# A change to a kernel

A Trainium2 kernel in raw Bass. Each change is traced through the code before it is run; then its result is given, and at the end why.

## The inputs

From the reference program:

~~~python
kernel_name = 'mk_vit_tower_cls_d2_tok_img2048_r4_3a06da'
~~~

The reference program's inputs, by name, type and shape:

~~~text
x: float32 [32, 64, 64, 2]
cls_tok: float32 [1, 1, 512]
L0_tok_A: float32 [64, 64, 64, 2]
L0_tok_B: float32 [64, 64, 2]
L0_tok_log_dt: float32 [64, 1]
L0_attn_norm_w: float32 [512]
L0_attn_in_proj_w: float32 [2048, 512]
L0_attn_conv_w: float32 [1024, 1, 4]
L0_attn_conv_b: float32 [1024]
L0_attn_x_proj_w: float32 [33, 1024]
L0_attn_dt_w: float32 [1024, 1]
L0_attn_dt_b: float32 [1024]
L0_attn_A_log: float32 [1024, 16]
L0_attn_D_param: float32 [1024]
L0_attn_out_proj_w: float32 [512, 1024]
L0_ffn_router_w: float32 [32, 512]
L0_ffn_gate_w: float32 [32, 192, 512]
L0_ffn_up_w: float32 [32, 192, 512]
L0_ffn_down_w: float32 [32, 512, 192]
L1_attn_W_qkv: float32 [1536, 512]
L1_attn_W_o: float32 [512, 512]
L1_ffn_weight: float32 [512, 512]
L1_ffn_bias: float32 [512]
~~~

## The kernel

This version passes the check below. Parts that the changes do not touch are left out, as marked.

~~~python
from contextlib import ExitStack
import concourse.bass as bass
from concourse import mybir
F32 = mybir.dt.float32
ALU = mybir.AluOpType
ACT = mybir.ActivationFunctionType
AX = mybir.AxisListType
P = 128
HEADS = 64
NS = 64
BATCH = 32
TOK = HEADS + 1
T = BATCH * TOK
D = 512
FT = D // P
def ssm_kernels(nc, hT, ident, A_rows, A_cols, B_in, C_in, log_dt, cls_tok, slots_d, after):
# ... lines 17 to 20 left out
    with ExitStack() as ctx:
        def sb(name, shape):
            return ctx.enter_context(nc.sbuf_tensor(name, shape, F32))
        def sem(name):
            return ctx.enter_context(nc.semaphore(name))
# ... lines 26 to 46 left out
        zero = sb("a_zero", [P, 4, D])
        bank = [ctx.enter_context(nc.psum_tensor(f"a_bank{i}", [P, 512], F32)) for i in range(8)]
# ... lines 49 to 100 left out
        def _(act):
            act.wait_ge(small_in, 48)
            act.activation(dth[:, :], dth[:, :], ACT.Exp).then_inc(dt_ready, 1)
            def group(g):
                with act.Fori(0, NIT) as it:
                    for u in range(4):
                        act.wait_ge(x_done, (g * NIT + it) * 4 + u + 1)
                        act.activation(U[:, 4 * u:4 * u + 4, 0:P], bank[4 + u % 2][:, :].rearrange("p (h n) -> p h n", h=4),
                                       ACT.Copy).then_inc(x_ready, 1)
                for s in range(STEPS):
                    m = 1 << s
                    for q in range(UQ):
                        act.wait_ge(uv_done, g * (UQ * STEPS) + s * UQ + q + 1)
                        got = bank[q % 4][:, :].rearrange("p (h n) -> p h n", h=2)
                        act.activation(U[:, 2 * q:2 * q + 2, 0:P], got[:, :, 0:P], ACT.Copy).then_inc(u_ready, 1)
                        act.activation(U[:, 2 * q:2 * q + 2, P + m:P + 2 * m], got[:, :, P:P + m],
                                       ACT.Copy).then_inc(u_ready, 1)
                hv = hT[:, :, :].rearrange("p j (c t) -> p j c t", t=TOK)
                for f in range(4):
                    act.wait_ge(k_done, g * 4 + f + 1)
                    act.activation(hv[:, :, :, bass.ds(g * GH + (1 + 4 * f), 4)],
                                   bank[f][:, :].rearrange("p (h j c) -> p j c h", h=4, j=FT), ACT.Copy).then_inc(k_ready, 1)
# ... lines 123 to 126 left out
        def _(pe):
            pe.wait_ge(setup, 5)
            def turn_sums(g):
                pe.wait_ge(prep, g * PREP + 6)
                pe.transpose(bank[6][0:2 * GH, 0:P], rs[:, :], ident[:, :]).then_inc(norms_t, 1)
# ... lines 132 to 200 left out
        def _(dve):
            dve.memset(signs[:, :], -1.0).then_inc(setup, 1)
            dve.memset(ones[:, :], 1.0).then_inc(setup, 1)
            dve.tensor_scalar(two_i[:, :], ident[:, :], 2.0, None, ALU.mult).then_inc(setup, 1)
# ... lines 205 to 216 left out
            hv = hT[:, :, :].rearrange("p j (c t) -> p j c t", t=TOK)
# ... lines 218 to 223 left out
            def prepare(g, step):
# ... lines 225 to 233 left out
                elif step == 2:
                    dve.wait_ge(prep, base + 1)
                    dve.tensor_tensor(AT[:, :, :], AT[:, :, :], heads(ident[:, :]), ALU.add).then_inc(prep, 1)
                elif step == 3:
                    dve.wait_ge(prep, base + 2)
                    dve.tensor_tensor(rawU[:, :, :], rawU[:, :, :], heads(ident[:, :]), ALU.add).then_inc(prep, 1)
                elif step == 4:
                    dve.wait_ge(prep, base + 4)
                    dve.tensor_reduce(rs[:, 0:GH], AT[:, :, :], AX.X, ALU.add, apply_absolute_value=True).then_inc(prep, 1)
                elif step == 5:
                    dve.tensor_reduce(rs[:, GH:2 * GH], rawU[:, :, :], AX.X, ALU.add, apply_absolute_value=True).then_inc(prep, 1)
                elif step == 6:
                    dve.wait_ge(norms_t, 2 * g + 1)
                    dve.tensor_reduce(m32[:, :], bank[6][0:2 * GH, 0:P], AX.X, ALU.max).then_inc(prep, 1)
                    dve.wait_ge(prep, base + 7)
                    dve.tensor_scalar(dg[:, :], ident[0:2 * GH, 0:2 * GH], m32[:, 0:1], None, ALU.mult).then_inc(prep, 1)
# ... lines 250 to 256 left out
            def group(g, last=False):
# ... lines 258 to 281 left out
                for M in (U, V):
                    dve.scalar_tensor_tensor(out=M[:, :, 0:P], in0=M[:, :, 0:P], scalar=2.0, in1=heads(ident[:, :]),
                                             op0=ALU.mult, op1=ALU.subtract).then_inc(g_ready, 1)
                for s in range(STEPS - 1):
                    for q in range(UQ):
                        dve.wait_ge(uv_done, g * (UQ * STEPS) + s * UQ + q + 1)
                        got = bank[4 + q % 4][:, :].rearrange("p (h n) -> p h n", h=2)
                        if s == 0:
                            dve.tensor_tensor(L[:, 2 * q:2 * q + 2, 0, :], got[:, :, P:P + BATCH],
                                              V[:, 2 * q:2 * q + 2, P:P + BATCH], ALU.add).then_inc(v_ready, 1)
# ... lines 292 to 307 left out
GB = 4
GT = GB * TOK
NG = BATCH // GB
DI = 2 * D
# ... lines 312 to 314 left out
KC = 4
EPS = 1e-5
MB = 2
MT = MB * TOK
# ... lines 319 to 326 left out
class MambaWeights:
    def __init__(self, nc, ctx):
        def sb(name, shape):
            return ctx.enter_context(nc.sbuf_tensor("m_" + name, shape, F32))
        self.w_in = sb("w_in", [P, FT, 2 * DI])
        self.w_out = sb("w_out", [P, ET, D])
# ... lines 333 to 338 left out
        self.Dp = sb("D", [P, ET])
        self.norm_w = sb("norm_w", [P, FT])
        self.loaded = ctx.enter_context(nc.semaphore("m_weights"))
# ... lines 342 to 347 left out
def mamba(nc, hT, ident, mean_w, xs_d, w):
# ... lines 349 to 352 left out
    with ExitStack() as ctx:
        def sb(name, shape):
            return ctx.enter_context(nc.sbuf_tensor("m_" + name, shape, F32))
        def sem(name):
            return ctx.enter_context(nc.semaphore("m_" + name))
        w_in, w_out, w_x, conv_w, conv_b = w.w_in, w.w_out, w.w_x, w.conv_w, w.conv_b
        dt_w, dt_b, A, Dp, norm_w, weights = w.dt_w, w.dt_b, w.A, w.Dp, w.norm_w, w.loaded
# ... lines 360 to 366 left out
        scale = sb("scale", [P, 2, MT])
        eps = sb("eps", [P, 2])
# ... lines 369 to 380 left out
        py = [ctx.enter_context(nc.psum_tensor(f"m_py{i}", [P, 512], F32)) for i in range(2)]
# ... lines 382 to 396 left out
        def images(ap):
            return ap.rearrange("p (b t) -> p b t", t=TOK)
# ... lines 399 to 418 left out
        def _(pe):
            def mean(q, bank):
                for k in range(FT):
                    mm = pe.matmul(py[bank][:, MT:2 * MT], mean_w[:, :], hT[:, k, bass.ds(q * MT, MT)], start=(k == 0), stop=(k == FT - 1))
                mm.then_inc(mean_done, 1)
            def var(q, bank):
                pe.wait_ge(sq_ready, q + 1)
                for k in range(FT):
                    mm = pe.matmul(py[bank][:, MT:2 * MT], mean_w[:, :], sq[:, k, :], start=(k == 0), stop=(k == FT - 1))
# ... lines 428 to 470 left out
            def turn(g, b, first=False, last=False, more=True):
                for u in range(NU):
# ... lines 473 to 482 left out
                    for n in range(HN):
                        mm = pe.matmul(py[k % 2][:, 0:MT], ident[:, :], hs[u % NB][:, n, :],
# ... lines 485 to 500 left out
            pe.wait_ge(weights, 16 * 10)
# ... lines 502 to 524 left out
        def _(act):
            act.wait_ge(weights, 16 * 10)
# ... lines 527 to 532 left out
            def log_var(q, first=False):
# ... lines 534 to 537 left out
                act.activation(scale[:, 0, :], variance[:, :], ACT.Ln, bias=eps[:, 0:1]).then_inc(ln_ready, 1)
                act.activation(scale[:, 1, :], variance[:, :], ACT.Ln, bias=eps[:, 1:2], scale=1.0 + EPS).then_inc(ln_ready, 1)
            def root(q):
                act.wait_ge(ln_ready, q * 2 + 2)
                act.activation(scale[:, :, :], scale[:, :, :], ACT.Exp, scale=-0.5).then_inc(scale_ready, 1)
            def tap_piece(q, b, j):
                act.wait_ge(in_done, q * 2 * NP + j + 1)
                for at, e in enumerate(PIECES[j]):
                    act.activation(xc[b][:, e, :], pw[j][:, at * MT:(at + 1) * MT], ACT.Identity, bias=conv_b[:, e:e + 1],
                                   scale=conv_w[:, e, KC - 1:KC]).then_inc(tap0, 1)
# ... lines 548 to 555 left out
            def take_xs(q, first=False):
# ... lines 557 to 560 left out
                act.activation(xs[:, :], pw[0][0:XP, 0:MT], ACT.Copy).then_inc(xs_ready, 1)
            def steps(q, b, first=False):
                act.wait_ge(s_done, q + 1)
                for e in range(ET):
                    act.activation(dt[b][:, e, :], pw[1][:, 0:MT], ACT.Identity, bias=dt_b[:, e:e + 1],
                                   scale=dt_w[:, e:e + 1]).then_inc(x_ready, 1)
# ... lines 567 to 571 left out
                act.activation(ex[:, :, :], ex[:, :, :], ACT.Exp, scale=-1.0).then_inc(ln_steps, 1)
# ... lines 573 to 577 left out
            def turn(g, b, first=False, last=False, more=True):
                act.wait_ge(dt_ready, g + 1)
                for u in range(NU):
# ... lines 581 to 585 left out
                    for n in range(HN):
                        at = k * ST + half * HN + n
                        act.activation(images(dA[u % NB][:, n, :])[:, :, 1:TOK], images(dt[b][:, k, :])[:, :, 1:TOK],
                                       ACT.Exp, scale=A[:, at:at + 1]).then_inc(dA_ready, 1)
# ... lines 590 to 605 left out
            for k in range(FT // 2, FT):
                act.activation(w_in[:, k, :], w_in[:, k, :], ACT.Identity, scale=norm_w[:, k:k + 1]).then_inc(scaled, 1)
# ... lines 608 to 625 left out
        def _(pool):
# ... lines 627 to 631 left out
            def residual(q, step):
                if step == 0:
                    pool.wait_ge(scale_ready, q + 1)
                    pool.tensor_tensor(sq[:, :, :], dev[:, :, :], scale[:, 0, :].unsqueeze(1).broadcast_to([P, FT, MT]),
                                       ALU.mult).then_inc(n_ready, 1)
                else:
                    here = hT[:, :, bass.ds(q * MT, MT)]
                    pool.wait_ge(n_ready, q + 1)
                    pool.tensor_tensor(here, here, sq[:, :, :], ALU.add).then_inc(n_added, 1)
            def log_step(q, b, step):
# ... lines 642 to 647 left out
                elif step == 2:
                    pool.wait_ge(log_steps, q * 3 + 2)
                    pool.tensor_tensor(lp[:, :, :], lp[:, :, :], e1[:, :, :], ALU.add).then_inc(log_steps, 1)
                else:
                    pool.wait_ge(log_steps, q * 3 + 3)
                    pool.tensor_tensor(dt[b][:, :, :], dt[b][:, :, :], lp[:, :, :], ALU.add).then_inc(dt_ready, 1)
# ... lines 654 to 678 left out
        def _(dve):
            dve.sem_inc(h_ready, 4)
            dve.memset(eps[:, 0:1], EPS).then_inc(zeros_set, 1)
            dve.memset(eps[:, 1:2], EPS * EPS).then_inc(zeros_set, 1)
            for i in range(NB):
                dve.memset(dA[i][:, :, :].rearrange("p n (b t) -> p n b t", t=TOK)[:, :, :, 0], 0.0).then_inc(zeros_set, 1)
# ... lines 685 to 696 left out
            def scale_x(q, b):
                dve.wait_ge(scale_ready, q + 1)
                dve.tensor_tensor(xg[b][:, :, :], dev[:, :, :], scale[:, 1, :].unsqueeze(1).broadcast_to([P, FT, MT]),
                                  ALU.mult).then_inc(xg_ready, 1)
            def conv_piece(q, b, j):
# ... lines 702 to 704 left out
                for s in range(1, KC):
                    for at, e in enumerate(PIECES[j]):
                        to = images(xc[b][:, e, :])[:, :, s:TOK]
                        if s > 1:
                            dve.wait_ge(taps, done + n * (s - 2) + at + 1)
                        dve.scalar_tensor_tensor(out=to, in0=images(pw[j][:, at * MT:(at + 1) * MT])[:, :, 0:TOK - s],
                                                 scalar=conv_w[:, e, KC - 1 - s:KC - s], in1=to,
                                                 op0=ALU.mult, op1=ALU.add).then_inc(conv_ready if s == KC - 1 else taps, 1)
# ... lines 713 to 724 left out
            def add_tiles(g, part):
# ... lines 726 to 730 left out
                dve.tensor_tensor(here, here, pw[2 - 2 * part][:, 0:n * MT].rearrange("p (j t) -> p j t", t=MT), ALU.add).then_inc(h_ready, 1)
            def turn(g, b, first=False, last=False, more=True):
                for u in range(NU):
# ... lines 734 to 750 left out
                    dve.tensor_tensor_scan(hs[u % NB][:, :, :].rearrange("p n t -> p (n t)"),
                                           dA[u % NB][:, :, :].rearrange("p n t -> p (n t)"), bu, 0.0,
                                           ALU.mult, ALU.add).then_inc(scanned, 1)
# ... lines 754 to 767 left out
            dve.wait_ge(weights, 16 * 10)
# ... lines 769 to 778 left out
            for k in range(ET):
                dve.tensor_scalar(skip[:, k, :], ident[:, :], Dp[:, k:k + 1], None, ALU.mult).then_inc(skip_set, 1)
# ... lines 781 to 795 left out
I = 192
TT = 104
NT = T // TT
CT = 4 * TT
# ... lines 800 to 804 left out
def route(nc, hT, ident, mean_w, router_d, tri_d, iota_e_d, iota_j_d, first_d, x_tok, weight, slot, tile_end, tile_slot, tile_need, pairs):
    with ExitStack() as ctx:
        def sb(name, shape, dt=F32):
            return ctx.enter_context(nc.sbuf_tensor("r_" + name, shape, dt))
        def pb(name):
            return ctx.enter_context(nc.psum_tensor("r_" + name, [P, 512], F32))
        def sem(name):
            return ctx.enter_context(nc.semaphore("r_" + name))
# ... lines 813 to 817 left out
        first = sb("first", [P, E, NT])
        eps = sb("eps", [P, 1])
        xl = [sb(f"xl{i}", [P, FT, CT]) for i in range(2)]
# ... lines 821 to 824 left out
        which = sb("which", [TT, NT, 8], mybir.dt.uint32)
# ... lines 826 to 845 left out
        lg_done, lg_ready, tr_done, tr_ready, eps_set = map(sem, ("lg_done", "lg_ready", "tr_done", "tr_ready", "eps_set"))
# ... lines 847 to 854 left out
        def _(pe):
            pe.wait_ge(loaded, 16 * 5)
            def mean(c):
                for k in range(FT):
                    mm = pe.matmul(bm[:, 0:CT], mean_w[:, :], hT[:, k, bass.ds(c * CT, CT)], start=(k == 0), stop=(k == FT - 1))
                mm.then_inc(mean_done, 1)
            def chunk(c, b, more=True):
                pe.wait_ge(sq_ready, c + 1)
                for k in range(FT):
                    mm = pe.matmul(bv[:, 0:CT], mean_w[:, :], sq[:, k, :], start=(k == 0), stop=(k == FT - 1))
# ... lines 865 to 869 left out
                for q in range(4):
                    for k in range(FT):
                        mm = pe.matmul(bl[0:TT, q * E:(q + 1) * E], xl[b][:, k, q * TT:(q + 1) * TT], router[:, k, :],
                                       start=(k == 0), stop=(k == FT - 1))
                mm.then_inc(lg_done, 1)
                for q in range(4):
                    pe.wait_ge(tr_ready, c * 4 + q + 1)
                    for k in range(FT):
                        mm = pe.transpose(bt[q][0:TT, k * P:(k + 1) * P], xl[b][:, k, q * TT:(q + 1) * TT], ident[:, :])
# ... lines 879 to 893 left out
        def _(act):
            act.sem_inc(tr_ready, 4)
            act.wait_ge(eps_set, 2)
            def square(c, b):
                act.wait_ge(dev_ready, c + 1)
                act.activation(sq[:, :, :], xl[b][:, :, :], ACT.Square).then_inc(sq_ready, 1)
            def chunk(c, b, more=True):
                act.wait_ge(var_done, c + 1)
                act.activation(rstd[:, :], bv[:, 0:CT], ACT.Sqrt, bias=eps[:, 0:1]).then_inc(sd_ready, 1)
                if more:
                    square(c + 1, 1 - b)
                for q in range(4):
                    act.wait_ge(tr_done, c * 4 + q + 1)
                    act.activation(x_tok[:, bass.ds(c * 4 + q, 1), :], bt[q][0:TT, :].unsqueeze(1), ACT.Copy).then_inc(tr_ready, 1)
# ... lines 908 to 915 left out
        def _(dve):
            dve.sem_inc(lg_ready, 1)
            dve.memset(eps[:, :], EPS).then_inc(eps_set, 1)
            dve.memset(ones[:, :], 1.0).then_inc(eps_set, 1)
            def deviations(c, b, first=False):
# ... lines 921 to 923 left out
                dve.tensor_tensor(xl[b][:, :, :], hT[:, :, bass.ds(c * CT, CT)], bm[:, 0:CT].unsqueeze(1).broadcast_to([P, FT, CT]),
                                  ALU.subtract).then_inc(dev_ready, 1)
            def chunk(c, b, more=True):
# ... lines 927 to 929 left out
                dve.tensor_tensor(xl[b][:, :, :], xl[b][:, :, :], rstd[:, :].unsqueeze(1).broadcast_to([P, FT, CT]),
# ... lines 931 to 957 left out
            dve.tensor_reduce(chosen[:, :, :], hot[:, :, :, :].rearrange("p n k e -> p n e k"), AX.X, ALU.add).then_inc(step, 1)
            dve.wait_ge(exp_ready, 1)
            dve.tensor_reduce(wsum[:, :], weight[:, :, :], AX.X, ALU.add).then_inc(step, 1)
# ... lines 961 to 970 left out
            dve.tensor_tensor_scan(upto[:, :, :].rearrange("p e n -> p (e n)"), first[:, :, :].rearrange("p e n -> p (e n)"),
                                   total[:, :, :].rearrange("p e n -> p (e n)"), 0.0, ALU.mult, ALU.add).then_inc(step, 1)
            dve.wait_ge(step, 9)
            dve.tensor_scalar(tiles[:, :], upto[:, :, NT - 1], 1.0 / P, (P - 1) / P - 0.5 + 0.5 / P, ALU.mult, ALU.add).then_inc(step, 1)
            dve.wait_ge(step, 10)
            dve.tensor_scalar(tiles[:, :], tiles[:, :], ROUND, -ROUND, ALU.add, ALU.add).then_inc(step, 1)
# ... lines 977 to 979 left out
            dve.tensor_tensor_scan(ends[:, :], first[:, 0, 1:2].broadcast_to([P, E]), tiles[:, :], 0.0, ALU.mult, ALU.add).then_inc(step, 1)
# ... lines 981 to 987 left out
            dve.tensor_tensor(offs[:, :, :], upto[0:TT, :, :], base[0:TT, :].unsqueeze(2).broadcast_to([TT, E, NT]), ALU.add).then_inc(step, 1)
            dve.wait_ge(step, 18)
            for half in range(2):
                n = slice(half * (NT // 2), (half + 1) * (NT // 2))
                dve.tensor_tensor(pos[:, n, :], offs[:, :, n].rearrange("p e n -> p n e"),
                                  bt[half][0:TT, 0:HALF].rearrange("p (n e) -> p n e", e=E), ALU.add).then_inc(step, 1)
# ... lines 994 to 997 left out
            dve.tensor_reduce(slotf[:, :, :], hot[:, :, :, :], AX.X, ALU.add).then_inc(step, 1)
# ... lines 999 to 1003 left out
            dve.tensor_reduce(te[:, :], cmp[:, :, :], AX.X, ALU.add).then_inc(step, 1)
# ... lines 1005 to 1007 left out
            dve.tensor_scalar(tq[:, :], te[:, :], 1.0 / RING, -(RING - 1) / (2 * RING), ALU.mult, ALU.add).then_inc(step, 1)
            dve.wait_ge(step, 30)
            dve.tensor_scalar(tq[:, :], tq[:, :], ROUND, -ROUND, ALU.add, ALU.add).then_inc(step, 1)
            dve.wait_ge(step, 31)
            dve.scalar_tensor_tensor(out=tile_slot[:, :], in0=tq[0:1, :], scalar=-float(RING), in1=te[0:1, :],
                                     op0=ALU.mult, op1=ALU.add).then_inc(step, 1)
            dve.tensor_scalar(half_tiles[:, :], ends[0:1, E - 1:E], 0.5, -0.75, ALU.mult, ALU.add).then_inc(step, 1)
            dve.wait_ge(step, 33)
            dve.tensor_scalar(pairs[:, :], half_tiles[:, :], ROUND, -ROUND, ALU.add, ALU.add).then_inc(step, 1)
            dve.tensor_scalar(tile_need[:, :], te[0:1, :], 1.0, 48.0, ALU.add, ALU.mult).then_inc(step, 1)
def experts(nc, ident, x_tok, slot, tile_end, tile_slot, tile_need, pairs, w_gu_d, w_d0_d, w_d1_d, slots_d):
    I2 = I - P
    with ExitStack() as ctx:
        def sb(name, shape):
            return ctx.enter_context(nc.sbuf_tensor("e_" + name, shape, F32))
        def pb(name):
            return ctx.enter_context(nc.psum_tensor("e_" + name, [P, 512], F32))
        def sem(name):
            return ctx.enter_context(nc.semaphore("e_" + name))
        w_gu = sb("w_gu", [P, RING * FT, 2 * I])
        w_d = sb("w_d", [P, RING * 2, D])
        x = [sb(f"x{i}", [P, D]) for i in range(2)]
# ... lines 1030 to 1033 left out
        y = [sb(f"y{i}", [P, D]) for i in range(2)]
# ... lines 1035 to 1037 left out
        pY = [pb(f"pY{i}") for i in range(2)]
# ... lines 1039 to 1076 left out
        def _(pe):
            def ring_of(j):
                return pe.value_load(tile_slot[0:1, bass.ds(j, 1)], min_val=0, max_val=RING - 1)
            def turn_x(j, r, pair):
                pe.wait_ge(x_in[r], pair * 16 + 16)
                for k in range(FT):
                    mm = pe.transpose(pX[r][:, k * P:(k + 1) * P], x[r][:, k * P:(k + 1) * P], ident[:, :])
# ... lines 1084 to 1093 left out
            def turn_h(j, r):
                pe.wait_ge(h_ready, j + 1)
                pe.transpose(pH[r][:, 0:P], h[r][:, 0:P], ident[:, :])
                pe.transpose(pH[r][0:I2, P:2 * P], h[r][:, P:I], ident[:, :]).then_inc(h_turned, 1)
            def down(j, r):
# ... lines 1099 to 1101 left out
                pe.matmul(pY[r][:, :], hTr[r][:, 0, :], w_d[:, bass.ds(ring * 2, 1), :], start=True, stop=False)
                pe.matmul(pY[r][:, :], hTr[r][0:I2, 1, :], w_d[0:I2, bass.ds(ring * 2 + 1, 1), :],
# ... lines 1104 to 1120 left out
        def _(act):
# ... lines 1122 to 1127 left out
            def store(j, r, pair):
                act.wait_ge(y_done, j + 1)
                act.wait_ge(y_out[r], pair * 16 + 16)
                act.activation(y[r][:, :], pY[r][:, :], ACT.Copy).then_inc(y_ready, 1)
# ... lines 1132 to 1143 left out
            for r in range(2):
                act.wait_ge(y_out[r], more * 16 + 32)
                act.activation(y[r][:, 0:1], y[r][:, 0:1], ACT.Copy)
# ... lines 1147 to 1171 left out
DH = D // AH
HQ = P // DH
EPS_W = 1e-10
def batch_of(q):
    def tiles_until(n):
        return -(-n * GT // TT)
    return list(range(tiles_until(q), tiles_until(q + 1))) if q < NG else []
def combine_attention_and_linear(nc, hT, ident, mean_w, weight, slot, y_d, w_qk_d, w_v_d, w_o_d, w_f_d, bias_d, cos_d, sin_d, out_d):
# ... lines 1180 to 1183 left out
    with ExitStack() as ctx:
        def sb(name, shape):
            return ctx.enter_context(nc.sbuf_tensor("t_" + name, shape, F32))
        def sem(name):
            return ctx.enter_context(nc.semaphore("t_" + name))
        w_qk = sb("w_qk", [P, FT, 2 * D])
        w_v = sb("w_v", [P, FT, D])
        w_o = sb("w_o", [P, FT, D])
        w_f = sb("w_f", [P, FT, D])
        w_t = sb("w_t", [P, FT, D])
        bias = sb("bias", [P, FT])
        cos = sb("cos", [P, GT])
        sin = sb("sin", [P, GT])
        absum = sb("absum", [P, 1])
        scale = sb("scale", [P, 2])
        mask = sb("mask", [TOK, HB * TOK])
        eps = sb("eps", [P, 1])
        xl = [sb(f"xl{i}", [P, FT, GT]) for i in range(2)]
        sq = [sb(f"sq{i}", [P, FT, GT]) for i in range(2)]
        rstd = [sb(f"rstd{i}", [P, GT]) for i in range(2)]
        raw = sb("raw", [P, 2 * FT, GT])
# ... lines 1205 to 1210 stand in the diff
        den = [sb(f"den{i}", [TOK, AH]) for i in range(2)]
        PT = [sb(f"PT{i}", [TOK, 8, TOK]) for i in range(2)]
        yT = sb("yT", [P, FT, GT])
        ho = sb("ho", [P, FT, GT])
        got = [ctx.enter_context(nc.sbuf_tensor(f"t_got{i}", [TT, D], F32)) for i in range(3 * TOPK)]
        acc = [ctx.enter_context(nc.sbuf_tensor(f"t_acc{i}", [TT, D], F32)) for i in range(3)]
        pS = ctx.enter_context(nc.psum_tensor("t_pS", [P, 3, 512], F32))
        pT = ctx.enter_context(nc.psum_tensor("t_pT", [P, 2, 512], F32))
# ... lines 1219 to 1230 stand in the diff
            sem, ("pt_done", "pt_ready", "y_done", "y_ready", "o_done", "h_ready", "f_done", "out_ready", "stored"))
        got_in = [sem(f"got_in{i}") for i in range(3 * TOPK)]
        taken, turned, added = map(sem, ("taken", "turned", "added"))
        block = ctx.enter_context(nc.Block())
        def place(c):
            batch = next(b for b in map(batch_of, range(NG)) if c in b)
            return batch.index(c)
        def users(c):
# ... lines 1239 to 1245 stand in the diff
            for g in range(NG):
                sp.wait_ge(out_ready, g * FT + FT)
                sp.dma_start(out_d[:, :, bass.ds(g * GT, GT)], ho[:, :, :]).then_inc(stored, 16)
            sp.wait_ge(stored, 16 * NG + 16)
        @block.gpsimd
        def _(pool):
            pool.memset(mask[:, :], 0.0).then_inc(mask_set, 1)
            pool.wait_ge(mask_set, 1)
            pool.affine_select(out=mask[:, :], in_=mask[:, :], compare_op=ALU.is_ge, fill=-3.0e38, base=0,
                               pattern=[[0, HB], [-1, TOK]], channel_multiplier=1).then_inc(mask_set, 1)
            pool.sem_inc(stored, 16)
            def gather(c):
                for k in range(TOPK):
                    at = place(c) * TOPK + k
                    if users(c):
                        pool.wait_ge(taken, users(c)[-1] * TOPK + k + 1)
                    pool.indirect_dma_start(got[at][:, :], None, y_d,
                                            bass.IndirectOffsetOnAxis(ap=slot[:, c, k:k + 1], axis=0)).then_inc(got_in[at], 16)
            def times_sin(q):
                pool.wait_ge(rot_steps, q * 2 + 2)
                pool.tensor_tensor(sh[:, :, :], sh[:, :, :], sin[:, :].unsqueeze(1).broadcast_to([P, 2 * FT, GT]),
                                   ALU.mult).then_inc(sin_ready, 1)
            def turn(g, last=False):
                for b in range(GB):
# ... lines 1270 to 1277 stand in the diff
                gather(c)
            times_sin(0)
            for c in batch_of(2):
                gather(c)
            for g in range(NG):
# ... lines 1283 to 1291 stand in the diff
                    mm = pe.transpose(pR[bank][:, k * TT:(k + 1) * TT], acc[place(c)][:, k * P:(k + 1) * P], ident[0:TT, 0:TT])
                mm.then_inc(turned, 1)
            def mean(n, q):
                for k in range(FT):
                    mm = pe.matmul(pR[1 - n][:, 0:GT], mean_w[:, :], hT[:, k, bass.ds(q * GT, GT)], start=(k == 0), stop=(k == FT - 1))
                mm.then_inc(mean_done[n], 1)
            def var(n, q):
                pe.wait_ge(sq_ready[n], q + 1)
                for k in range(FT):
                    mm = pe.matmul(pR[1 - n][:, 0:GT], mean_w[:, :], sq[n][:, k, :], start=(k == 0), stop=(k == FT - 1))
                mm.then_inc(var_done[n], 1)
            def project(bank, w, m, x, done):
                for k in range(FT):
                    mm = pe.matmul(pR[bank][:, 0:GT], w[:, k, m * P:(m + 1) * P], x[:, k, :], start=(k == 0), stop=(k == FT - 1))
                mm.then_inc(done, 1)
            def linear(g, more):
                pe.wait_ge(ln_ready[1], g + 1)
                for m in range(FT):
                    if m == 1 and more:
                        pe.wait_ge(sd_ready[0], g + 3)
                    if m == 1 and batch_of(g + 3):
                        pe.wait_ge(added, batch_of(g + 3)[-1] + 1)
                    if m == 0 and batch_of(g + 3):
                        pe.wait_ge(added, batch_of(g + 3)[1] + 1)
                    if m >= 2:
                        pe.wait_ge(out_ready, g * FT + m - 1)
                    project(m % 2, w_f, m, xl[1], f_done)
            def q_k(q, part, first=False):
                if part == 0:
                    pe.wait_ge(ln_ready[0], q + 1)
                for m in range(4 * part, 4 * part + 4):
                    if m >= 2:
                        pe.wait_ge(qk_ready, q * 2 * FT + m - 1)
                    elif not first:
                        pe.wait_ge(out_ready, (q - 2) * FT + m + 3)
# ... lines 1327 to 1341 stand in the diff
                    pe.wait_ge(rope_ready, g + 1)
                    pe.wait_ge(v_ready, g * GB + GB)
                pe.wait_ge(s_ready, 2 * (g * GB + b) + 2)
                def score(bank, at):
                    i, r = BANKS[bank][at]
                    return pe.matmul(pS[0:TOK, bank, at * TOK:(at + 1) * TOK],
                                     qk[r * DH:(r + 1) * DH, i, b * TOK:(b + 1) * TOK],
                                     qk[r * DH:(r + 1) * DH, FT + i, b * TOK:(b + 1) * TOK], start=True, stop=True)
                for bank in range(2):
                    for at in range(FT):
                        mm = score(bank, at)
                mm.then_inc(rows_done, 1)
                for at in range(FT):
                    score(2, at)
                pe.wait_ge(rows_done, g * GB + b + 1)
# ... lines 1357 to 1360 left out
            def values(g, b):
                pe.wait_ge(p_ready, g * GB + b + 1)
                for half in range(2):
                    n = 2 * b + half
                    pe.wait_ge(pt_ready, g * 2 * GB + n + 1)
                    for at in range(8 * half, 8 * half + 8):
                        mm = pe.transpose(pT[0:TOK, at // 4 % 2, at % 4 * TOK:(at % 4 + 1) * TOK], S[b % 2][:, at, :],
                                          ident[0:TOK, 0:TOK])
                    mm.then_inc(pt_done, 1)
                for half in range(2):
                    pe.wait_ge(pt_ready, g * 2 * GB + 2 * b + half + 2)
                    if half == 0:
                        pe.wait_ge(y_ready, g * GB + b + 1)
                    for at in range(8 * half, 8 * half + 8):
                        i, r = ORDER[at]
                        h = i * HQ + r
                        mm = pe.matmul(pY[r * DH:(r + 1) * DH, i * TOK:(i + 1) * TOK], v[b][:, h * DH:(h + 1) * DH],
                                       PT[half][:, at % 8, :], start=True, stop=True)
                mm.then_inc(y_done, 1)
            def turn(g, first=False, last=False):
                batch = batch_of(g + 2)
# ... lines 1382 to 1402 left out
                    if not first:
                        pe.wait_ge(sd_ready[1], g)
                    turn_sum(batch[1], 0)
                if len(batch) > 2:
                    pe.wait_ge(sd_ready[0], g + 2)
                    turn_sum(batch[2], 1)
                values(g, 1)
                if not first:
                    linear(g - 1, not last)
                scores(g, 3)
                if not last:
                    q_k(g + 1, 0, first)
# ... lines 1415 to 1420 stand in the diff
                pe.wait_ge(y_ready, g * GB + GB + 1)
                for m in range(FT):
                    if m >= 2:
                        pe.wait_ge(h_ready, g * FT + m - 1)
                    elif not last:
                        pe.wait_ge(v_ready, (g + 1) * GB + m + 3)
# ... lines 1427 to 1433 stand in the diff
                turn_sum(c, c % 2)
# ... lines 1435 to 1443 stand in the diff
            for g in range(NG):
                turn(g, first=g == 0, last=g == NG - 1)
            pe.wait_ge(h_ready, NG * FT)
            mean(1, NG - 1)
            var(1, NG - 1)
            linear(NG - 1, False)
        @block.scalar
        def _(act):
# ... lines 1452 to 1458 stand in the diff
            def root(n, q):
                act.wait_ge(var_done[n], q + 1)
                act.activation(rstd[n][:, :], pR[1 - n][:, 0:GT], ACT.Sqrt, bias=eps[:, 0:1]).then_inc(sd_ready[n], 1)
            def take_qk(q, part, first=False):
                if part == 0 and not first:
                    act.wait_ge(rope_ready, q)
# ... lines 1465 to 1470 stand in the diff
                    act.activation(v[b][:, :], pR[b % 2][0:TOK, :], ACT.Copy).then_inc(v_ready, 1)
            def exps(g, b):
                act.wait_ge(sub_ready, g * GB + b + 1)
                act.activation(S[b % 2][:, :, :], S[b % 2][:, :, :], ACT.Exp).then_inc(exp_ready, 1)
            def take_image(g, b, first):
                for half in range(2):
                    act.wait_ge(pt_done, g * 2 * GB + 2 * b + half + 1)
                    if b or not first:
                        act.wait_ge(y_done, g * GB + b)
                    act.activation(PT[half][:, :, :].rearrange("p (i n) k -> p i (n k)", i=2),
                                   pT[0:TOK, :, 0:HQ * TOK], ACT.Copy).then_inc(pt_ready, 1)
                if b == 0 and not first:
                    act.wait_ge(o_done, g * FT)
                act.wait_ge(y_done, g * GB + b + 1)
                act.activation(yT[:, :, b * TOK:(b + 1) * TOK], pY[:, 0:FT * TOK].rearrange("p (i q) -> p i q", i=FT),
                               ACT.Copy).then_inc(y_ready, 1)
            def turn(g, first=False, last=False):
# ... lines 1488 to 1492 left out
                exps(g, 1)
                if not first:
                    root(1, g - 1)
                if not last:
                    root(0, g + 1)
                take_image(g, 0, first)
                take_image(g, 1, first)
                exps(g, 2)
                if not last:
                    take_qk(g + 1, 0)
                exps(g, 3)
# ... lines 1504 to 1509 stand in the diff
            square(0, 0)
# ... lines 1511 to 1516 stand in the diff
            square(1, NG - 1)
# ... lines 1518 to 1529 stand in the diff
                dve.reciprocal(scale[:, 1:2], scale[:, 1:2]).then_inc(wt, 1)
                dve.wait_ge(wt, 5)
                dve.tensor_scalar(w_t[:, :, :], w_f[:, :, :], scale[:, 1:2], ROUND, ALU.mult, ALU.add).then_inc(wt, 1)
                dve.wait_ge(wt, 6)
                dve.tensor_scalar(w_t[:, :, :], w_t[:, :, :], -ROUND, -1.0, ALU.add, ALU.max).then_inc(wt, 1)
                dve.wait_ge(wt, 7)
                dve.tensor_scalar(w_t[:, :, :], w_t[:, :, :], 1.0, scale[:, 0:1], ALU.min, ALU.mult).then_inc(wt, 1)
                dve.wait_ge(wt, 8)
                dve.tensor_tensor(w_t[:, :, :], w_t[:, :, :], w_f[:, :, :], ALU.subtract).then_inc(wt, 1)
                dve.wait_ge(wt, 9)
                dve.tensor_tensor(w_f[:, :, :], w_f[:, :, :], w_t[:, :, :], ALU.add).then_inc(wt, 1)
            def weighted_sum(c):
                for k in range(TOPK):
# ... lines 1543 to 1548 left out
                    else:
                        dve.wait_ge(taken, c * TOPK + k)
                        dve.scalar_tensor_tensor(out=acc[place(c)][:, :], in0=got[at][:, :], scalar=weight[:, c, k:k + 1],
                                                 in1=acc[place(c)][:, :], op0=ALU.mult, op1=ALU.add).then_inc(taken, 1)
            def add_sum(c, bank):
                dve.wait_ge(turned, c + 1)
                to = hT[:, :, c * TT:(c + 1) * TT]
                dve.tensor_tensor(to, to, pR[bank][:, 0:FT * TT].rearrange("p (k t) -> p k t", k=FT), ALU.add).then_inc(added, 1)
            def deviations(n, q, first=False):
                dve.wait_ge(mean_done[n], q + 1)
                if n == 0 and not first:
                    dve.wait_ge(v_ready, q * GB)
                dve.tensor_tensor(xl[n][:, :, :], hT[:, :, bass.ds(q * GT, GT)],
                                  pR[1 - n][:, 0:GT].unsqueeze(1).broadcast_to([P, FT, GT]), ALU.subtract).then_inc(dev_ready[n], 1)
            def normalize(n, q):
# ... lines 1564 to 1566 left out
                dve.tensor_tensor(xl[n][:, :, :], xl[n][:, :, :], rstd[n][:, :].unsqueeze(1).broadcast_to([P, FT, GT]),
                                  ALU.mult).then_inc(ln_ready[n], 1)
            def rotate(q):
                dve.wait_ge(qk_ready, q * 2 * FT + 2 * FT)
                dve.tensor_tensor(qc[:, :, :], raw[:, :, :], cos[:, :].unsqueeze(1).broadcast_to([P, 2 * FT, GT]),
# ... lines 1572 to 1574 left out
            def end_rotation(q, first=False):
                if not first:
                    dve.wait_ge(s_done, q * GB)
                dve.wait_ge(sin_ready, q + 1)
                dve.wait_ge(rot_steps, q * 2 + 1)
                dve.tensor_tensor(qk[:, :, :], qc[:, :, :], sh[:, :, :], ALU.add).then_inc(rope_ready, 1)
                dve.wait_ge(rope_ready, q + 1)
            def open_scores(g, b):
                n = g * GB + b + 1
                dve.wait_ge(s_done, n)
                if b >= 2:
                    dve.wait_ge(pt_done, g * 2 * GB + 2 * b - 2)
                dve.scalar_tensor_tensor(out=S[b % 2][:, 0:2 * HB, :].rearrange("p (j h) k -> p j (h k)", j=2),
                                         in0=pS[0:TOK, 0:2, 0:HB * TOK], scalar=DH ** -0.5,
                                         in1=mask[:, :].unsqueeze(1).broadcast_to([TOK, 2, HB * TOK]),
                                         op0=ALU.mult, op1=ALU.add).then_inc(s_ready, 1)
                dve.scalar_tensor_tensor(out=S[b % 2][:, 2 * HB:AH, :].rearrange("p h k -> p (h k)"),
                                         in0=pS[0:TOK, 2, 0:FT * TOK], scalar=DH ** -0.5, in1=mask[:, 0:FT * TOK],
                                         op0=ALU.mult, op1=ALU.add).then_inc(s_ready, 1)
                dve.wait_ge(s_ready, 2 * n + 2)
                dve.tensor_reduce(top[b % 2][:, :], S[b % 2][:, :, :], AX.X, ALU.max).then_inc(top_ready, 1)
            def close_scores(g, b):
                n = g * GB + b + 1
                s = S[b % 2][:, :, :]
                dve.wait_ge(exp_ready, n)
                dve.tensor_reduce(den[b % 2][:, :], s, AX.X, ALU.add).then_inc(den_steps, 1)
# ... lines 1601 to 1603 left out
                dve.tensor_tensor(s, s, den[b % 2][:, :].unsqueeze(2).broadcast_to([TOK, AH, TOK]), ALU.mult).then_inc(p_ready, 1)
            def result(g):
                dve.wait_ge(stored, g * 16 + 16)
                for m in range(FT):
                    dve.wait_ge(f_done, g * FT + m + 1)
                    dve.scalar_tensor_tensor(out=ho[:, m, :], in0=pR[m % 2][:, 0:GT], scalar=bias[:, m:m + 1],
                                             in1=hT[:, m, bass.ds(g * GT, GT)], op0=ALU.add, op1=ALU.add).then_inc(out_ready, 1)
            def turn(g, first=False, last=False):
                batch = batch_of(g + 2)
# ... lines 1613 to 1636 left out
                    end_rotation(g + 1)
                for c in batch_of(g + 3):
                    weighted_sum(c)
                for m in range(FT):
                    dve.wait_ge(o_done, g * FT + m + 1)
                    here = hT[:, m, bass.ds(g * GT, GT)]
                    dve.tensor_tensor(here, here, pR[m % 2][:, 0:GT], ALU.add).then_inc(h_ready, 1)
                dve.wait_ge(h_ready, g * FT + FT)
            for c in batch_of(0):
                weighted_sum(c)
                if c >= 1:
                    add_sum(c - 1, (c - 1) % 2)
# ... lines 1649 to 1661 stand in the diff
            dve.wait_ge(wt, 10)
            for g in range(NG):
                turn(g, first=g == 0, last=g == NG - 1)
            deviations(1, NG - 1)
            normalize(1, NG - 1)
            result(NG - 1)
def constants(nc, ident, mean_w):
    with ExitStack() as ctx:
        zeroed = ctx.enter_context(nc.semaphore("const_zeroed"))
        block = ctx.enter_context(nc.Block())
        @block.gpsimd
        def _(pool):
            pool.memset(mean_w[:, :], 1.0 / D)
            pool.memset(ident[:, :], 0.0).then_inc(zeroed, 1)
            pool.wait_ge(zeroed, 1)
            pool.affine_select(out=ident[:, :], in_=ident[:, :], compare_op=ALU.not_equal, fill=1.0, base=0,
                               pattern=[[-1, P]], channel_multiplier=1)
def tower(nc, a, out):
    I32 = mybir.dt.int32
    with ExitStack() as ctx:
        def sb(name, shape, dt=F32):
            return ctx.enter_context(nc.sbuf_tensor(name, shape, dt))
# ... lines 1684 to 1686 left out
        ident = sb("ident", [P, P])
        mean_w = sb("mean_w", [P, P])
        slots = dram("slots", [SLOTS * P, D])
        xs = dram("xs", [2 * ST, MT])
        constants(nc, ident, mean_w)
        with ExitStack() as mixer:
            w = MambaWeights(nc, mixer)
            ssm_kernels(nc, hT, ident, a["A_rows"], a["A_cols"], a["ssm_B"], a["ssm_C"], a["log_dt"], a["cls_tok"], slots,
                        lambda sp: w.load(sp, a))
            mamba(nc, hT, ident, mean_w, xs, w)
        with ExitStack() as after_moe:
            weight = after_moe.enter_context(nc.sbuf_tensor("weight", [TT, NT, TOPK], F32))
            slot = after_moe.enter_context(nc.sbuf_tensor("slot", [TT, NT, TOPK], mybir.dt.uint32))
            with ExitStack() as moe:
                def msb(name, shape, dt=F32):
                    return moe.enter_context(nc.sbuf_tensor(name, shape, dt))
                x_tok = msb("x_tok", [TT, NT, D])
# ... lines 1704 to 1707 left out
                route(nc, hT, ident, mean_w, a["router"], a["tri"], a["iota_e"], a["iota_j"], a["first"],
                      x_tok, weight, slot, tile_end, tile_slot, tile_need, pairs)
                experts(nc, ident, x_tok, slot, tile_end, tile_slot, tile_need, pairs, a["gate_up_w"], a["down_w0"], a["down_w1"], slots)
            combine_attention_and_linear(nc, hT, ident, mean_w, weight, slot, slots, a["qk_w"], a["v_w"], a["o_w"], a["lin_w"],
                                         a["lin_b"], a["cos"], a["sin"], out)
def _layout(np, x, cls_tok, L0_tok_A, L0_tok_B, L0_tok_log_dt, L0_attn_norm_w, L0_attn_in_proj_w, L0_attn_conv_w,
# ... lines 1714 to 1727 left out
    ang = np.repeat(np.arange(TOK, dtype=np.float32)[:, None] * inv[None, :], 2, axis=-1)
    sign = np.tile(np.array([-1.0, 1.0], np.float32), DH // 2)[:, None]
    return {
# ... lines 1731 to 1740 left out
        "qk_w": tiles(L1_attn_W_qkv[:2 * D].T), "v_w": tiles(L1_attn_W_qkv[2 * D:].T), "o_w": tiles(L1_attn_W_o.T),
        "lin_w": tiles(L1_ffn_weight.T), "lin_b": tiles(L1_ffn_bias),
        "cos": np.tile(np.cos(ang).T, (HQ, GB)).astype(np.float32), "sin": np.tile(np.sin(ang).T * sign, (HQ, GB)).astype(np.float32),
        "tri": (np.arange(TT)[:, None] < np.arange(TT)[None, :]).astype(np.float32),
        "iota_e": np.tile(np.arange(E, dtype=np.float32), (TT, 1)), "iota_j": np.tile(np.arange(SLOTS, dtype=np.float32), (P, 1)),
        "first": np.tile((np.arange(NT) != 0).astype(np.float32), (P, E, 1)),
    }
def kernel(**inputs):
# ... lines 1749 to 1761 left out
    return _np.ascontiguousarray(got.transpose(2, 1, 0)).reshape(BATCH, TOK, D)
~~~

## The check

Each version is built for the chip and then run in the instruction-level simulator with its race detector on. The run must end, and the outputs must be finite and agree with the reference within bounds. A version can fail by a data race, a semaphore race, a deadlock, NaN or inf, wrong values, a read of memory that it has not written, or a refusal by the build. The simulator fills memory that was never written with NaN and refuses most reads of bytes that still belong to an earlier tile.

## Change 1, to the kernel above

~~~diff
--- before.py
+++ after.py
@@ -1205,6 +1205,7 @@
         qk = sb("qk", [P, 2 * FT, GT])
         qc = sb("qc", [P, 2 * FT, GT])
         sh = sb("sh", [P, 2 * FT, GT])
+        vT = sb("vT", [P, FT, GT])
         v = [sb(f"v{i}", [TOK, D]) for i in range(GB)]
         S = [sb(f"S{i}", [TOK, AH, TOK]) for i in range(2)]
         top = [sb(f"top{i}", [TOK, AH]) for i in range(2)]
@@ -1219,12 +1220,13 @@
         pY = ctx.enter_context(nc.psum_tensor("t_pY", [P, 512], F32))
         pR = [ctx.enter_context(nc.psum_tensor(f"t_pR{i}", [P, 512], F32)) for i in range(2)]
         weights, mask_set, wt = map(sem, ("weights", "mask_set", "wt"))
+        eps_set = sem("eps_set")
         mean_done, dev_ready, sq_ready, var_done, sd_ready, rstd_ready, ln_ready = (
             [sem(f"{what}{i}") for i in range(2)]
             for what in ("mean_done", "dev_ready", "sq_ready", "var_done", "sd_ready", "rstd_ready", "ln_ready"))
         qk_done, qk_ready, v_done, v_ready, rot_steps, sin_ready, rope_ready = map(
             sem, ("qk_done", "qk_ready", "v_done", "v_ready", "rot_steps", "sin_ready", "rope_ready"))
-        rows_done = sem("rows_done")
+        rows_done, vt_done, vt_ready = sem("rows_done"), sem("vt_done"), sem("vt_ready")
         s_done, s_ready, top_ready, sub_ready, exp_ready, den_steps, p_ready = map(
             sem, ("s_done", "s_ready", "top_ready", "sub_ready", "exp_ready", "den_steps", "p_ready"))
         pt_done, pt_ready, y_done, y_ready, o_done, h_ready, f_done, out_ready, stored = map(
@@ -1239,7 +1241,7 @@
             return [t for t in range(c) if place(t) == place(c)]
         @block.sync
         def _(sp):
-            for t, d in ((w_f, w_f_d), (w_qk, w_qk_d), (w_v, w_v_d), (w_o, w_o_d)):
+            for t, d in ((w_qk, w_qk_d), (w_v, w_v_d), (w_f, w_f_d), (w_o, w_o_d)):
                 sp.dma_start(t[:, :, :], d).then_inc(weights, 16)
             for t, d in ((bias, bias_d), (cos, cos_d), (sin, sin_d)):
                 sp.dma_start(t[:, :], d).then_inc(weights, 16)
@@ -1270,8 +1272,8 @@
                     pool.wait_ge(top_ready, g * GB + b + 1)
                     pool.tensor_tensor(S[b % 2][:, :, :], S[b % 2][:, :, :],
                                        top[b % 2][:, :].unsqueeze(2).broadcast_to([TOK, AH, TOK]), ALU.subtract).then_inc(sub_ready, 1)
-                    if b < len(batch_of(g + 3)):
-                        gather(batch_of(g + 3)[b])
+                    for c in {1: batch_of(g + 3)[:2], 2: batch_of(g + 3)[2:]}.get(b, []):
+                        gather(c)
                 if not last:
                     times_sin(g + 1)
             for c in batch_of(0) + batch_of(1):
@@ -1283,9 +1285,6 @@
                 turn(g, last=g == NG - 1)
         @block.tensor
         def _(pe):
-            pe.wait_ge(wt, 1)
-            pe.matmul(pY[:, 0:1], mean_w[:, :], absum[:, :], start=True, stop=True).then_inc(wt, 1)
-            pe.wait_ge(weights, 7 * 16)
             def turn_sum(c, bank):
                 pe.wait_ge(taken, c * TOPK + TOPK)
                 for k in range(FT):
@@ -1327,15 +1326,21 @@
                     elif q == 1:
                         pe.wait_ge(added, batch_of(2)[1 + m] + 1)
                     project(m % 2, w_qk, m, xl[0], qk_done)
+            def v_columns(q):
+                for m in range(FT):
+                    if m < 2:
+                        pe.wait_ge(qk_ready, q * 2 * FT + 2 * FT - 1 + m)
+                    else:
+                        pe.wait_ge(vt_ready, q * FT + m - 1)
+                    project(m % 2, w_v, m, xl[0], vt_done)
             def values_of(q):
                 for b in range(GB):
                     if b < 2:
-                        pe.wait_ge(qk_ready, q * 2 * FT + 2 * FT - 1 + b)
+                        pe.wait_ge(vt_ready, q * FT + FT)
                     else:
                         pe.wait_ge(v_ready, q * GB + b - 1)
-                    for k in range(FT):
-                        mm = pe.matmul(pR[b % 2][0:TOK, :], xl[0][:, k, b * TOK:(b + 1) * TOK], w_v[:, k, :],
-                                       start=(k == 0), stop=(k == FT - 1))
+                    for m in range(FT):
+                        mm = pe.transpose(pR[b % 2][0:TOK, m * P:(m + 1) * P], vT[:, m, b * TOK:(b + 1) * TOK], ident[:, :])
                     mm.then_inc(v_done, 1)
             def scores(g, b):
                 if b == 0:
@@ -1415,6 +1420,7 @@
                 values(g, 2)
                 if not last:
                     q_k(g + 1, 1)
+                    v_columns(g + 1)
                 values(g, 3)
                 if not last:
                     values_of(g + 1)
@@ -1427,7 +1433,6 @@
                     else:
                         pe.wait_ge(out_ready, (g - 1) * FT + m + 3)
                     project(m % 2, w_o, m, yT, o_done)
-            pe.wait_ge(wt, 3)
             for c in batch_of(0):
                 if c >= 2:
                     pe.wait_ge(added, c - 1)
@@ -1435,9 +1440,13 @@
             pe.wait_ge(added, len(batch_of(0)))
             mean(0, 0)
             var(0, 0)
+            pe.wait_ge(weights, 7 * 16)
             q_k(0, 0, first=True)
             q_k(0, 1)
+            v_columns(0)
             values_of(0)
+            pe.wait_ge(wt, 1)
+            pe.matmul(pY[:, 0:1], mean_w[:, :], absum[:, :], start=True, stop=True).then_inc(wt, 1)
             for b, c in enumerate(batch_of(1)):
                 pe.wait_ge(v_ready, GB - 1 + b)
                 turn_sum(c, b)
@@ -1452,7 +1461,7 @@
             act.sem_inc(s_ready, 2)
             act.sem_inc(pt_ready, 1)
             act.sem_inc(y_ready, 1)
-            act.wait_ge(wt, 3)
+            act.wait_ge(eps_set, 1)
             def square(n, q):
                 act.wait_ge(dev_ready[n], q + 1)
                 act.activation(sq[n][:, :, :], xl[n][:, :, :], ACT.Square).then_inc(sq_ready[n], 1)
@@ -1465,6 +1474,12 @@
                 for m in range(4 * part, 4 * part + 4):
                     act.wait_ge(qk_done, q * 2 * FT + m + 1)
                     act.activation(raw[:, m, :], pR[m % 2][:, 0:GT], ACT.Copy).then_inc(qk_ready, 1)
+            def take_columns(q, first=False):
+                if not first:
+                    act.wait_ge(v_done, q * GB)
+                for m in range(FT):
+                    act.wait_ge(vt_done, q * FT + m + 1)
+                    act.activation(vT[:, m, :], pR[m % 2][:, 0:GT], ACT.Copy).then_inc(vt_ready, 1)
             def take_v(q):
                 for b in range(GB):
                     act.wait_ge(v_done, q * GB + b + 1)
@@ -1504,6 +1519,7 @@
                 take_image(g, 2, first)
                 if not last:
                     take_qk(g + 1, 1)
+                    take_columns(g + 1)
                 take_image(g, 3, first)
                 if not last:
                     take_v(g + 1)
@@ -1511,6 +1527,7 @@
             root(0, 0)
             take_qk(0, 0, first=True)
             take_qk(0, 1)
+            take_columns(0, first=True)
             take_v(0)
             for g in range(NG):
                 turn(g, first=g == 0, last=g == NG - 1)
@@ -1518,12 +1535,10 @@
             root(1, NG - 1)
         @block.vector
         def _(dve):
-            dve.memset(eps[:, :], EPS)
-            dve.wait_ge(weights, 16 * 7)
-            dve.tensor_reduce(absum[:, :], w_f[:, :, :], AX.XY, ALU.add, apply_absolute_value=True).then_inc(wt, 1)
-            dve.wait_ge(wt, 2)
-            dve.tensor_scalar(scale[:, 0:1], pY[:, 0:1], 1.0 / D, None, ALU.mult).then_inc(wt, 1)
+            dve.memset(eps[:, :], EPS).then_inc(eps_set, 1)
             def ternary():
+                dve.wait_ge(wt, 2)
+                dve.tensor_scalar(scale[:, 0:1], pY[:, 0:1], 1.0 / D, None, ALU.mult).then_inc(wt, 1)
                 dve.wait_ge(wt, 3)
                 dve.tensor_scalar(scale[:, 1:2], scale[:, 0:1], EPS_W, None, ALU.add).then_inc(wt, 1)
                 dve.wait_ge(wt, 4)
@@ -1649,13 +1664,15 @@
             add_sum(2, 0)
             deviations(0, 0, first=True)
             normalize(0, 0)
-            ternary()
             for c in batch_of(1):
                 weighted_sum(c)
+            dve.wait_ge(weights, 16 * 7)
+            dve.tensor_reduce(absum[:, :], w_f[:, :, :], AX.XY, ALU.add, apply_absolute_value=True).then_inc(wt, 1)
             rotate(0)
             end_rotation(0, first=True)
             for b, c in enumerate(batch_of(1)):
                 add_sum(c, b)
+            ternary()
             for c in batch_of(2):
                 weighted_sum(c)
             dve.wait_ge(mask_set, 2)
~~~

### Trace

1. Hunks in order.
 - Adds SBUF `vT` [128, 4, 260] fp32.
 - Adds semaphores `eps_set`, `vt_done`, `vt_ready`.
 - The sync queue issues `w_qk`, `w_v`, `w_f`, `w_o` in that order; `weights` still totals 7*16.
 - Pool: gathers for group g+3 move from b=0,1,2 to b=1 (first two) and b=2 (rest).
 - PE: the opening `wt` wait, absum matmul and `weights` wait are removed.
 - PE: `v_columns` is new, on `pR[0/1]`; `values_of` becomes transposes of `vT`.
 - PE `turn` calls `v_columns(g + 1)` after `q_k(g + 1, 1)`.
 - PE prologue: `wt >= 3` is removed; `weights` moves before `q_k`; the `pY[:, 0:1]` matmul moves after `values_of(0)`.
 - ACT: `eps_set` replaces `wt`; `take_columns` is added in prologue and turns.
 - DVE: memset increments `eps_set`; the absum reduce, the `scale` op and `ternary()` move later.

2. Space: `vT` costs 4*260*4 = 4160 bytes per partition. With DH = 32 implied by `ORDER` halves of 8 (AH = 16) and HB = 6, the tensors other than `vT`, `got`, `weight` and `slot` come to about 174.5 KB including `hT` (33280), against about 212.9 KB usable. `got` adds 6144 bytes per TOPK; TOPK's value is left out, so the total cannot be closed exactly. TOPK of 2 gives about 191 KB after the change and 4 gives about 204 KB. Nothing printed shows an overflow. Three more semaphores stay within the 256 on the core, of which some are reserved.

3. Are the shapes of the new V path right? `project(m % 2, w_v, m, xl[0], vt_done)` computes `w_v[:, k, m*128:(m+1)*128].T @ xl[0][:, k, :]` over k=0..3, giving [128 columns, 260 tokens]. It is 1040 bytes in one bank. `vT[:, m, b*65:(b+1)*65]` is [128, 65], the identity is [128, 128], and the output `pR[b % 2][0:65, m*128:(m+1)*128]` is [65, 128]. Four of these fill 512 columns, one bank. This equals the old `v[b]`, token by column. The route code's `bt[q][0:TT, ...]` transposes have the same operand form. The later transposes' bit clears do not hurt: the Trainium skill's PSUM page says packed transposes in one bank are fine because nothing accumulates.

4. Banks in the prologue, q=0. `v_columns` m=0 waits `qk_ready >= 7`, meaning ACT took q_k m=6 from bank 0; m=1 waits 8 (m=7, bank 1). m=2 waits `vt_ready >= 1`, and m=3 waits 2. `values_of` b=0 and b=1 wait `vt_ready >= 4`: both banks are drained and all of `vT` is written. b=2 waits `v_ready >= 1`, b=3 waits 2. `turn_sum` for tiles 3 and 4 waits `v_ready` 3 and 4, so banks 0 and 1 are free. Every reuse has a completion wait.

5. Middle trip, q=1 (g=0). m=0 waits `qk_ready >= 15`, m=1 waits 16; m=2,3 wait `vt_ready >= 5, 6`; transposes wait 8. Does anything else on PE touch `pR` between `v_columns(1)` and `values_of(1)`? Only `values(0, 3)`, which writes `pT` and `pY`. For q=7, the last, the thresholds are `qk_ready` 63 and 64 and `vt_ready` 29, 30 and 32, all reached since `take_columns` adds 4 per group. At g=7 both sides are under `if not last`, so counts match.

6. Can ACT overwrite `vT` early? `take_columns(q)` begins with `act.wait_ge(v_done, q * GB)`. For q=1 that is 4, reached after the last transpose of image 3 of q=0; PE completes matmuls in program order. The overwrite is closed.

7. Is `xl[0]` still protected? `deviations(0, q)` waits `v_ready >= q * GB`; that implies the transposes ran, which implies `vt_ready` was full, so `v_columns(q-1)` had finished reading `xl[0]`. The old guard is now stricter than necessary, and holds.

8. Order cycle between PE and ACT in a turn? PE: `values(g,2)`, `q_k(g+1,1)`, `v_columns(g+1)`, `values(g,3)`, `values_of(g+1)`. ACT: `take_image(g,2)`, `take_qk(g+1,1)`, `take_columns(g+1)`, `take_image(g,3)`, `take_v(g+1)`. The sequences correspond. `take_columns` needs `v_done` of the previous group, already past. `v_columns` needs only `take_qk` and `take_columns`. No cycle. `v[b]` is rewritten only after `take_image(g,3)` has waited for `y_done` of image 3, and that program order is unchanged.

9. Removed waits. Before the new PE `weights` wait, PE uses `acc`, `ident`, `mean_w`, `hT`, `sq`, none of them loaded by these DMAs; `w_qk` and `w_v` come after `pe.wait_ge(weights, 7 * 16)`. The wait needs the full total, so partial sums from seven in-flight DMAs cannot satisfy it. ACT's `root` needs `eps`: `act.wait_ge(eps_set, 1)` covers it. DVE's `cos` use in `rotate(0)` now follows its own full `weights` wait. Pool's `sin` use waits `rot_steps >= 2`, produced by `rotate(0)` after that wait.

10. The `wt` chain. Reduce → 1; PE matmul waits 1 → 2; `ternary` waits 2, scale → 3; wait 3 → 4; reciprocal after 4 → 5; then 6, 7, 8, 9, 10. Final `wt >= 10` matches. Two engines increment it, but each increment follows the previous value, so no wait is ambiguous. `w_f` is read by the reduce before the in-place add after 9. PE's `linear(0)` waits `ln_ready[1]`, which DVE raises after its `wt >= 10` wait.

11. Could the later position deadlock? DVE: `normalize(0,0)`, sums of tiles 3 and 4, `weights`, reduce, `rotate(0)`. PE meanwhile runs `q_k`, `v_columns`, `values_of`, none needing DVE beyond `normalize`, then waits `wt >= 1`. DVE reaches the reduce before any wait on `qk_ready`. After the matmul PE does `turn_sum` for 3 and 4 (taken already), which serves `add_sum`; then `ternary` finds `wt` at 2. Pool gathers tiles 0 to 4 before `times_sin(0)`, so `end_rotation` gets `sin_ready`.

12. `pY` reuse: DVE reads `pY[:, 0:1]` in `ternary`; the next PE write is in `values(0,0)`, after `p_ready >= 1`, raised by DVE only after `ternary` and the `wt` 10 wait. No bank conflict.

13. Pool gathers: the first batches are [0,1,2], [3,4], [5,6,7], [8,9], [10,11,12]. At g=0, b=1 gathers 8 and 9; their last users 5 and 6 are summed before the group loop. At g=1, b=1 gathers 10 and 11 and b=2 gathers 12 (last user 7). DVE sums g+3 after `end_rotation(g+1)`, which needs `times_sin(g+1)`, later than b=3 on Pool. Every gather is issued before DVE needs it, and each `got` has its own semaphore. DVE lines 1613 to 1636 are left out, but their visible neighbours impose no earlier need.

14. Weighing: no fault was found. The riskiest new access is the rewrite of `vT` and of both `pR` banks in a steady turn; `act.wait_ge(v_done, q * GB)` and the `vt_ready` waits close it. The remaining doubt is the unprinted TOPK in the space total. The forecast is a pass.

Verdict before the run: it passes the check (chance of passing: 90 in 100).

### Result

The version passed the check. It also gave the right result on a Trainium2 chip.

## Why change 1 passed

A near version failed with a data race:

~~~text
RaceCondition: Single-core race (core 0)
WRITE(t_got8) without proper synchronization with prior op WRITE(t_got8) that updates t_got_in8 to 48, but this WRITE only waited on t_got_in8 >= 32. Both are SDMA packets (numbered per (queue, engine) ring, over the whole run, in the order their producers registered them): prior is packets on SWDGE queue 0 (qPoolDynamic) engines 0,1,2,3,4,5,6,7,8,9,10,11,12 (#234 on engine 0); current is packets on SWDGE queue 0 (qPoolDynamic) engines 0,4,5,6,7,8,9,10,11,12,13,14,15 (#238 on engine 0): the two DMAs spray these bytes over their engines differently (or the simulator does not know which engine m [cut]
[cut]
~~~

From that version to this one:

~~~diff
--- before.py
+++ after.py
@@ -1273,5 +1273,5 @@
                     pool.tensor_tensor(S[b % 2][:, :, :], S[b % 2][:, :, :],
                                        top[b % 2][:, :].unsqueeze(2).broadcast_to([TOK, AH, TOK]), ALU.subtract).then_inc(sub_ready, 1)
-                    for c in batch_of(g + 3)[0 if b == 1 else 2:b + 1] if b else []:
+                    for c in {1: batch_of(g + 3)[:2], 2: batch_of(g + 3)[2:]}.get(b, []):
                         gather(c)
                 if not last:
~~~

The riskiest place is Pool's gather schedule. `got` slots are reused with only `pool.wait_ge(taken, ...)` as guard, so each tile must be gathered exactly once. With 104-token tiles and 260-token groups, `batch_of(4)` is [10, 11, 12].

The passing line, `{1: batch_of(g + 3)[:2], 2: batch_of(g + 3)[2:]}.get(b, [])`, gives at g=1: b=1 → 10 and 11, b=2 → 12, b=3 → nothing. The near version's slice `[0 if b == 1 else 2:b + 1]` gives [2:3] at b=2 and [2:4] at b=3, so 12 is gathered twice.

Place 2 holds tiles 2, 7, 12 and 17, and tiles 2, 7 and 12 bring its semaphore to 16, 32 and 48. The second gather of 12 repeats the `taken` wait on tile 7, which proves only 32. That matches the message: the prior write "updates t_got_in8 to 48" while this one "only waited on t_got_in8 >= 32". Tile 12 is therefore the likely pair; the message names no tile.

The deciding rule is in the Trainium skill's DMA page: the queue does not order two DMAs on it that write the same bytes; a wait for the first one's completion semaphore does, and the message shows that this WRITE only waited on `t_got_in8 >= 32`. The rest holds through `vt_ready` and `v_done` for `vT`, through `qk_ready`, `vt_ready` and `v_ready` for the `pR` banks, and through the `wt` chain for `w_f`.

The trace in hindsight. Step 13 decided the riskiest part: it listed the first batches and ran g=1 as 10 and 11 at b=1 and 12 at b=2, last user 7, which is one gather per tile; it did not spell out that b=3 must add none. Steps 4 to 6 closed the `pR` and `vT` reuse, and steps 9 to 12 the moved `wt` work. The pass settles step 2's doubt about space, which rested on the unprinted TOPK, and step 13's about the left-out DVE lines, as far as the check and the chip run reach.

To carry over. When DMA issues into reused buffers are redistributed over loop trips, evaluate the slice for every trip, including the last, and check that each transfer is issued exactly once: a repeat passes the same consumer wait and leaves two unordered writes.
